# A change to a kernel

A Trainium2 kernel in Tile for eight cores. Each change is traced through the code before it is run; then its result is given, and at the end why.

## The inputs

From the reference program:

~~~python
kernel_name = 'mk_decoder_preln_d1_seqx_r8_994773'
~~~

The reference program's inputs, by name, type and shape, before any split over the cores:

~~~text
x: bfloat16 [32, 128, 128]
ctx_1024: bfloat16 [32, 128, 128]
L0_attn_w_in: bfloat16 [384, 128]
L0_attn_b_in: bfloat16 [384]
L0_attn_w_out: bfloat16 [128, 128]
L0_attn_b_out: bfloat16 [128]
L0_xattn_wq: bfloat16 [1024, 128]
L0_xattn_wk: bfloat16 [1024, 128]
L0_xattn_wv: bfloat16 [1024, 128]
L0_xattn_wo: bfloat16 [128, 1024]
L0_ffn_up: bfloat16 [8, 256, 128]
L0_ffn_gate: bfloat16 [8, 256, 128]
L0_ffn_down: bfloat16 [8, 128, 256]
L0_ffn_router: bfloat16 [8, 128]
L0_ffn_w_up_s: bfloat16 [256, 128]
L0_ffn_w_gate_s: bfloat16 [256, 128]
L0_ffn_w_down_s: bfloat16 [128, 256]
~~~

## The kernel

This version passes the check below. Lines that stand in the diff are not repeated here, as marked.

~~~python
import ml_dtypes
import numpy as np
from concourse import bass, mybir
from concourse.libnrt import (
    PhysicalAddress,
    get_dma_mask_from_physical,
    physical_to_logical_core_id,
)
BF = mybir.dt.bfloat16
H16 = mybir.dt.float16
F = mybir.dt.float32
AF = mybir.ActivationFunctionType
ALU = mybir.AluOpType
AX = mybir.AxisListType
ET = mybir.EngineType
G8 = [list(range(8))]
ALL = ("core_a", "core_b", "hbm")
ACT_SET = "natural_log_exp_and_others"
def input_shard_spec():
    return {
        "x": (ALL, None, None),
        "ctx_1024": (ALL, None, None),
        "L0_xattn_wq": (ALL, None),
        "L0_xattn_wk": (ALL, None),
        "L0_xattn_wv": (ALL, None),
        "L0_xattn_wo": (None, ALL),
        "L0_ffn_up": (ALL, None, None),
        "L0_ffn_gate": (ALL, None, None),
        "L0_ffn_down": (ALL, None, None),
        "L0_ffn_w_up_s": (ALL, None),
        "L0_ffn_w_gate_s": (ALL, None),
# ... lines 32 to 38 stand in the diff
    sin = np.tile(np.sin(ang), (4, 1))
    eye = np.eye(128)
    c16 = np.concatenate([eye, cos, sin, -sin], 1).astype(np.float16)
    pk, pq = pos[:, None], pos[None, :]
    mask = np.where((pk <= pq) & (pk >= pq - 32), 0.0, -1e30)
# ... lines 44 to 50 stand in the diff
    nc = tc.nc
    c16_np, cbf_np, c32_np = _tables()
# ... lines 53 to 73 stand in the diff
        nc.sync.dma_start(out=c16[:], in_=c16_d[:])
# ... lines 75 to 94 stand in the diff
        nc.sync.dma_start(out=wraw2[:, 4:6, :], in_=ins["L0_ffn_down"].rearrange("e c (k h) -> c (e k) h", k=2))
        wsraw = T("wsraw", [32, 2, 128], BF)
        nc.sync.dma_start(out=wsraw[:, 0, :], in_=ins["L0_ffn_w_up_s"][:, :])
        nc.sync.dma_start(out=wsraw[:, 1, :], in_=ins["L0_ffn_w_gate_s"][:, :])
        wds_raw = T("wds_raw", [128, 2, 128], BF)
# ... lines 100 to 413 stand in the diff
~~~

## The check

Each version is built for the chip and then run in the instruction-level simulator with its race detector on. The run must end, and the outputs must be finite and agree with the reference within bounds. A version can fail by a data race, a semaphore race, a deadlock, NaN or inf, wrong values, a read of memory that it has not written, or a refusal by the build. The simulator fills memory that was never written with NaN and refuses most reads of bytes that still belong to an earlier tile. Tile gives a tile its slot at its first write; tiles of one tag take their slots in the order in which the code first writes them, while other ready work may be reordered; a deadlock over slots is found when the kernel is built. The race detector takes semaphore waits and drains, with what follows from them, as order. Queue order serves between TensorE's matmuls and transposes, except in the row-tile case below; on another engine it does not order a compute instruction's write after an earlier compute instruction's read, whatever the distance. It also counts as data races, when nothing orders them, two engines on one PSUM bank and 32-partition quadrant, reads included; two matmuls from different row tiles of one tiling mode into one bank and quadrant; and two Pool instructions in which different Q7 cores both read or both write the same 16 partitions, the cores being counted from each operand's start partition. A wait on an engine's compute instruction covers its earlier compute instructions. Most reads of SBUF or PSUM bytes last written under another tensor's name are refused, padding included.

## Change 1, to the kernel above

~~~diff
--- before.py
+++ after.py
@@ -32,7 +32,7 @@
     }
 def _tables():
     tau = np.arange(128)
-    pos = 4 * (tau % 32) + tau // 32
+    pos = 2 * (tau % 64) + tau // 64
     f = 1.0 / 10000.0 ** (np.arange(0, 64, 2, dtype=np.float32) / 64)
     ang = (pos[None, :].astype(np.float32) * f[:, None]).astype(np.float32)
     cos = np.tile(np.cos(ang), (4, 1))
@@ -44,7 +44,7 @@
     cbf = np.concatenate([eye, mask], 1).astype(ml_dtypes.bfloat16)
     head_of = (np.arange(128) // 8) % 4
     qmask = (head_of[:, None] == np.arange(4)[None, :]).astype(np.float32)
-    desc = np.tile(np.arange(8, 0, -1, dtype=np.float32), (128, 4))
+    desc = np.tile(np.arange(8, 0, -1, dtype=np.float32), (128, 2))
     c32 = np.concatenate([qmask, desc], 1).astype(np.float32)
     return c16, cbf, c32
 def kernel(tc, ins, outs):
@@ -53,21 +53,22 @@
     c16_d = nc.inline_tensor(c16_np, name="c16")
     cbf_d = nc.inline_tensor(cbf_np, name="cbf")
     c32_d = nc.inline_tensor(c32_np, name="c32")
+    HF = range(2)
     with (
         tc.sbuf_pool(name="sb", bufs=1) as sb,
         tc.psum_pool(name="pr", bufs=1) as pr,
-        tc.psum_pool(name="pbig", bufs=2) as pbig,
-        tc.psum_pool(name="psm", bufs=3) as psm,
+        tc.psum_pool(name="ps", bufs=7) as psp,
     ):
-        def T(name, shape, dt):
-            return sb.tile(shape, dt, name=name)
-        def big():
-            return pbig.tile([128, 2, 512], F, name="big")
-        def sm(shape, dt):
-            return psm.tile(shape, dt, name="sm")
+        def T(name, shape, dt, bufs=None):
+            return sb.tile(shape, dt, name=name) if bufs is None else sb.tile(shape, dt, name=name, bufs=bufs)
+        def P(shape, dt=F):
+            return psp.tile(shape, dt, name="ps")
         nc.scalar.preload_act_table_set(ACT_SET)
-        x = T("x", [128, 4, 128], BF)
-        nc.sync.dma_start(out=x[:], in_=ins["x"].rearrange("b t c -> (b t) c").rearrange("(p j) c -> p j c", j=4))
+        def halves(src):
+            return src.rearrange("b t c -> (b t) c").rearrange("(h p j) c -> h p j c", h=2, j=2)
+        x = T("x", [128, 2, 2, 128], BF)
+        xs = halves(ins["x"])
+        nc.sync.dma_start(out=x[:, 0], in_=xs[0])
         cbf = T("cbf", [128, 256], BF)
         nc.scalar.dma_start(out=cbf[:], in_=cbf_d[:])
         c16 = T("c16", [128, 512], H16)
@@ -75,20 +76,21 @@
         ident = cbf[:, 0:128]
         mask = cbf[:, 128:256]
         ident16 = c16[:, 0:128]
+        win_raw = T("win_raw", [128, 4, 128], BF)
+        nc.scalar.dma_start(out=win_raw[:, 0:3, :], in_=ins["L0_attn_w_in"].rearrange("(k p) c -> p k c", p=128))
         wraw1 = T("wraw1", [128, 4, 128], BF)
         for i, n in enumerate(("L0_xattn_wq", "L0_xattn_wk", "L0_xattn_wv", "L0_xattn_wo")):
             nc.sync.dma_start(out=wraw1[:, i, :], in_=ins[n][:, :])
-        win_raw = T("win_raw", [128, 4, 128], BF)
-        nc.scalar.dma_start(out=win_raw[:, 0:3, :], in_=ins["L0_attn_w_in"].rearrange("(k p) c -> p k c", p=128))
-        nc.scalar.dma_start(out=win_raw[:, 3, :], in_=ins["L0_attn_w_out"][:, :])
-        ctx = T("ctx", [128, 4, 128], BF)
-        nc.sync.dma_start(out=ctx[:], in_=ins["ctx_1024"].rearrange("b t c -> (b t) c").rearrange("(p j) c -> p j c", j=4))
+        nc.scalar.dma_start(out=x[:, 1], in_=xs[1])
         bias = T("bias", [128, 512], BF)
         nc.gpsimd.memset(bias[:], 0.0)
-        nc.sync.dma_start(out=bias[0:1, 0:384], in_=ins["L0_attn_b_in"][:].unsqueeze(0))
+        nc.scalar.dma_start(out=bias[0:1, 0:384], in_=ins["L0_attn_b_in"][:].unsqueeze(0))
+        c32 = T("c32", [128, 20], F)
+        nc.scalar.dma_start(out=c32[:], in_=c32_d[:])
+        ctx = T("ctx", [128, 2, 2, 128], BF)
+        nc.sync.dma_start(out=ctx[:], in_=halves(ins["ctx_1024"]).rearrange("h p j c -> p h j c"))
         nc.sync.dma_start(out=bias[0:1, 384:512], in_=ins["L0_attn_b_out"][:].unsqueeze(0))
-        c32 = T("c32", [128, 36], F)
-        nc.sync.dma_start(out=c32[:], in_=c32_d[:])
+        nc.sync.dma_start(out=win_raw[:, 3, :], in_=ins["L0_attn_w_out"][:, :])
         wraw2 = T("wraw2", [128, 6, 128], BF)
         nc.sync.dma_start(out=wraw2[:, 0:2, :], in_=ins["L0_ffn_up"].rearrange("e (k p) c -> p (e k) c", p=128))
         nc.sync.dma_start(out=wraw2[:, 2:4, :], in_=ins["L0_ffn_gate"].rearrange("e (k p) c -> p (e k) c", p=128))
@@ -100,314 +102,365 @@
         nc.sync.dma_start(out=wds_raw[:], in_=ins["L0_ffn_w_down_s"].rearrange("c (k h) -> c k h", k=2))
         rt_raw = T("rt_raw", [8, 128], BF)
         nc.sync.dma_start(out=rt_raw[:], in_=ins["L0_ffn_router"][:, :])
-        ones = T("ones", [128, 512], BF)
+        ones = T("ones", [128, 256], BF)
         nc.gpsimd.memset(ones[:], 1.0)
         eps = T("eps", [128, 1], F)
         nc.gpsimd.memset(eps[:], 1e-5)
-        vh = T("vh", [128, 4, 16, 9], H16)
-        nc.gpsimd.memset(vh[:], 1.0)
-        vl = T("vl", [128, 4, 16, 9], H16)
-        nc.gpsimd.memset(vl[:], 0.0)
+        vh = [T(f"vh{h}", [128, 2, 16, 9], H16) for h in HF]
+        vl = [T(f"vl{h}", [128, 2, 16, 9], H16) for h in HF]
+        for h in HF:
+            nc.gpsimd.memset(vh[h][:], 1.0)
+            nc.gpsimd.memset(vl[h][:], 0.0)
+        vx = [T(f"vx{b}", [128, 16, 65], H16) for b in range(4)]
+        for b in range(4):
+            nc.gpsimd.memset(vx[b][:, :, 64:65], 1.0)
         w1 = T("w1", [128, 512], BF)
         wg1 = T("wg1", [128, 8, 512], BF)
-        pt = sm([128, 4, 128], BF)
-        for i in range(4):
-            nc.tensor.transpose(pt[:, i, :], wraw1[:, i, :], ident)
-        for i in range(2):
-            nc.vector.tensor_copy(
-                w1[:, i * 128:(i + 1) * 128].rearrange("c (o h f) -> c h f o", o=2, h=2),
-                pt[:, i, :].rearrange("c (h f o) -> c h f o", h=2, o=2),
-            )
-        nc.vector.tensor_copy(w1[:, 256:512], pt[:, 2:4, :].rearrange("p a b -> p (a b)"))
-        with tc.collective(replica_groups=G8, shared_outs=[wg1[:]], sems=1) as cc:
-            (recv,) = cc.sems
-            inc = cc.remote_dma_broadcast_einops(wg1[:], w1[:], remote_sem=recv, repeat="R p f -> S p R f")
-            cc.wait_inc(recv, inc, acquire=[wg1[:]])
-        def rstd_of(mv, name):
-            r = T(name, [128, 4], F)
+        w2 = T("w2", [128, 832], BF)
+        wg2 = T("wg2", [128, 8, 832], BF)
+        wl = T("wl", [128, 4, 128], BF)
+        wds = T("wds", [128, 2, 128], BF)
+        rT = T("rT", [128, 8], BF)
+        wqk = T("wqk", [128, 4, 8, 64], BF)
+        wgs = T("wgs", [128, 2, 8, 32], BF)
+        def send_weights1():
+            pt = P([128, 4, 128], BF)
+            for i in range(4):
+                nc.tensor.transpose(pt[:, i, :], wraw1[:, i, :], ident)
+            for i in range(2):
+                nc.vector.tensor_copy(
+                    w1[:, i * 128:(i + 1) * 128].rearrange("c (o h f) -> c h f o", o=2, h=2),
+                    pt[:, i, :].rearrange("c (h f o) -> c h f o", h=2, o=2),
+                )
+            nc.vector.tensor_copy(w1[:, 256:512], pt[:, 2:4, :].rearrange("p a b -> p (a b)"))
+            with tc.collective(replica_groups=G8, shared_outs=[wg1[:]], sems=1) as cc:
+                (recv,) = cc.sems
+                inc = cc.remote_dma_broadcast_einops(wg1[:], w1[:], remote_sem=recv, repeat="R p f -> S p R f")
+                cc.wait_inc(recv, inc, acquire=[wg1[:]])
+            for i in (2, 3, 0, 1):
+                nc.gpsimd.tensor_copy(wqk[:, i], wg1[:, :, i * 64:(i + 1) * 64])
+        def local_weights():
+            pt = P([128, 4, 128], BF)
+            for i in range(3):
+                nc.tensor.transpose(pt[:, i, :], win_raw[:, i, :], ident)
+            nc.scalar.copy(wl[:, 0:3], pt[:, 0:3])
+        def local_weights2():
+            pt = P([128, 128], BF)
+            nc.tensor.transpose(pt[:], win_raw[:, 3, :], ident)
+            nc.vector.tensor_copy(wl[:, 3], pt[:])
+        def send_weights2():
+            pt = P([128, 832], BF)
+            for i in range(6):
+                nc.tensor.transpose(pt[:, i * 128:(i + 1) * 128], wraw2[:, i, :], ident)
+            for i in range(2):
+                nc.tensor.transpose(pt[:, 768 + 32 * i:800 + 32 * i], wsraw[:, i, :], ident[0:32, 0:32])
+            nc.vector.tensor_copy(w2[:], pt[:])
+            with tc.collective(replica_groups=G8, shared_outs=[wg2[:]], sems=1) as cc:
+                (recv,) = cc.sems
+                inc = cc.remote_dma_broadcast_einops(wg2[:], w2[:], remote_sem=recv, repeat="R p f -> S p R f")
+                cc.wait_inc(recv, inc, acquire=[wg2[:]])
+            for i in range(2):
+                nc.gpsimd.tensor_copy(wgs[:, i], wg2[:, :, 768 + 32 * i:800 + 32 * i])
+            pt = P([128, 264], BF)
+            for i in range(2):
+                nc.tensor.transpose(pt[:, i * 128:(i + 1) * 128], wds_raw[:, i, :], ident)
+            nc.tensor.transpose(pt[:, 256:264], rt_raw[:], ident[0:8, 0:8])
+            nc.vector.tensor_copy(wds[:], pt[:, 0:256].rearrange("p (a b) -> p a b", a=2))
+            nc.vector.tensor_copy(rT[:], pt[:, 256:264])
+        def stats(src, name):
+            bs = T(name + "_bs", [128, 2, 6], F)
+            mv = T(name + "_mv", [128, 2, 2], F)
+            r = T(name + "_r", [128, 2], F)
+            for j in range(2):
+                nc.vector.bn_stats(bs[:, j, :], src[:, j, :])
+            for j in range(2):
+                nc.vector.bn_aggr(mv[:, j, :], bs[:, j, :])
             nc.scalar.activation(r[:], mv[:, :, 1], AF.Ln, bias=eps[:])
             nc.scalar.activation(r[:], r[:], AF.Exp, scale=-0.5)
-            return r
-        def stats(src, name):
-            bs = T(name + "_bs", [128, 4, 6], F)
-            mv = T(name + "_mv", [128, 4, 2], F)
-            for j in range(4):
-                nc.vector.bn_stats(bs[:, j, :], src[:, j, :])
-            for j in range(4):
-                nc.vector.bn_aggr(mv[:, j, :], bs[:, j, :])
-            return mv, rstd_of(mv, name + "_r")
-        mv1, r1 = stats(x, "ln1")
-        l1 = T("l1", [128, 4, 128], F)
-        for j in range(4):
-            nc.vector.tensor_scalar(l1[:, j, :], x[:, j, :], mv1[:, j, 0:1], r1[:, j:j + 1], ALU.subtract, ALU.mult)
-        l1h = T("l1h", [128, 4, 128], H16)
-        l1l = T("l1l", [128, 4, 128], H16)
-        nc.vector.tensor_copy(l1h[:], l1[:])
-        nc.vector.tensor_tensor(l1l[:], l1[:], l1h[:], ALU.subtract)
-        wl = T("wl", [128, 4, 128], BF)
-        pt = sm([128, 4, 128], BF)
-        for i in range(4):
-            nc.tensor.transpose(pt[:, i, :], win_raw[:, i, :], ident)
-        nc.scalar.copy(wl[:], pt[:])
-        def to_feature_major(src, dst, idt, dt, eng):
-            p = sm([128, 4, 128], dt)
-            for j in range(4):
-                nc.tensor.transpose(p[:, j, :], src[:, j, :], idt)
-            o = dst[:].rearrange("c (b j q) -> c j b q", b=4, j=4)
-            i = p[:].rearrange("c j (b q) -> c j b q", b=4)
-            if eng is nc.scalar:
-                nc.scalar.copy(o, i)
-            else:
-                eng.tensor_copy(o, i)
-        l1hT = T("l1hT", [128, 512], H16)
-        l1lT = T("l1lT", [128, 512], H16)
-        to_feature_major(l1h, l1hT, ident16, H16, nc.vector)
-        to_feature_major(l1l, l1lT, ident16, H16, nc.vector)
-        def proj(ps, w, b):
-            nc.tensor.matmul(ps, lhsT=b, rhs=ones[:], start=True, stop=False)
-            nc.tensor.matmul(ps, lhsT=w, rhs=l1hT[:], start=False, stop=False)
-            nc.tensor.matmul(ps, lhsT=w, rhs=l1lT[:], start=False, stop=True)
-        qk = big()
-        proj(qk[:, 1, :], wl[:, 1, :], bias[:, 128:256])
-        proj(qk[:, 0, :], wl[:, 0, :], bias[:, 0:128])
-        kT = T("kT", [128, 512], F)
-        q4 = T("q4", [128, 4, 4, 128], F)
-        nc.scalar.copy(kT[:], qk[:, 1, :])
-        qv = qk[:, 0, :].rearrange("e (b t) -> e b t", b=4)
-        for m in range(4):
-            if m % 2:
-                nc.scalar.activation(q4[:, :, m, :], qv, AF.Copy, scale=c32[:, m:m + 1])
-            else:
-                nc.vector.tensor_scalar(q4[:, :, m, :], qv, c32[:, m:m + 1], None, ALU.mult)
-        pv = sm([128, 4, 128], F)
-        for b in range(4):
-            bs_ = slice(b * 128, (b + 1) * 128)
-            nc.tensor.matmul(pv[:, b, :], lhsT=ones[:, 0:128], rhs=bias[:, 256:384], start=True, stop=False)
-            nc.tensor.matmul(pv[:, b, :], lhsT=l1hT[:, bs_], rhs=wl[:, 2, :], start=False, stop=False)
-            nc.tensor.matmul(pv[:, b, :], lhsT=l1lT[:, bs_], rhs=wl[:, 2, :], start=False, stop=True)
-        pvv = pv[:].rearrange("t b (h d) -> t b h d", h=16)
-        for b in range(4):
-            nc.vector.tensor_copy(vh[:, b, :, 0:8], pvv[:, b])
-            nc.vector.tensor_tensor(vl[:, b, :, 0:8], pvv[:, b], vh[:, b, :, 0:8], ALU.subtract)
-        res = pr.tile([128, 4, 128], F, name="res")
-        resf = res[:].rearrange("p j c -> p (j c)")
-        nc.tensor.matmul(resf, lhsT=ident, rhs=x[:].rearrange("p j c -> p (j c)"), start=True, stop=False)
-        nc.tensor.matmul(resf, lhsT=ident16, rhs=l1h[:].rearrange("p j c -> p (j c)"), start=False, stop=False)
-        nc.tensor.matmul(resf, lhsT=ident16, rhs=l1l[:].rearrange("p j c -> p (j c)"), start=False, stop=False)
-        nc.tensor.matmul(resf, lhsT=ones[:, 0:128], rhs=bias[:, 384:512].unsqueeze(1).to_broadcast([128, 4, 128]), start=False, stop=True)
-        pself = T("pself", [128, 4, 4, 4, 128], BF)
-        rec1 = T("rec1", [128, 4, 16], F)
-        o1 = T("o1", [128, 4, 128], H16)
-        oT = T("oT", [128, 512], H16)
+            return mv, r
+        def apply_ln(dst, src, mv, r):
+            for j in range(2):
+                nc.vector.tensor_scalar(dst[:, j, :], src[:, j, :], mv[:, j, 0:1], r[:, j:j + 1], ALU.subtract, ALU.mult)
+        def bjq(a):
+            return a.rearrange("c (b j q) -> c j b q", b=2, j=2)
+        res = pr.tile([128, 2, 2, 128], F, name="res")
+        def res_init():
+            rf = res[:].rearrange("p h j c -> p (h j c)")
+            nc.tensor.matmul(rf, lhsT=ident, rhs=x[:].rearrange("p h j c -> p (h j c)"), start=True, stop=False)
+            nc.tensor.matmul(rf, lhsT=ones[:, 0:128], rhs=bias[:, 384:512].unsqueeze(1).to_broadcast([128, 4, 128]), start=False, stop=True)
+        lT = [T(f"lT{h}", [128, 2, 256], H16) for h in HF]
+        kT = [T(f"kT{h}", [128, 256], F) for h in HF]
+        q4t = [T(f"q4t{h}", [128, 2, 4, 128], F) for h in HF]
+        oT = [T(f"oT{h}", [128, 256], H16) for h in HF]
+        ln1 = {}
+        def self_ln(h):
+            xh = x[:, h]
+            mv, r = stats(xh, f"ln1_{h}")
+            l1 = T(f"l1_{h}", [128, 2, 128], F)
+            apply_ln(l1, xh, mv, r)
+            lhl = T(f"lhl{h}", [128, 2, 2, 128], H16)
+            nc.vector.tensor_copy(lhl[:, 0], l1[:])
+            nc.vector.tensor_tensor(lhl[:, 1], l1[:], lhl[:, 0], ALU.subtract)
+            pt = P([128, 2, 2, 128], H16)
+            for i in range(2):
+                for j in range(2):
+                    nc.tensor.transpose(pt[:, i, j, :], lhl[:, i, j, :], ident16)
+            nc.vector.tensor_copy(bjq(lT[h][:, 0]), pt[:, 0].rearrange("c j (b q) -> c j b q", b=2))
+            nc.scalar.copy(bjq(lT[h][:, 1]), pt[:, 1].rearrange("c j (b q) -> c j b q", b=2))
+            ln1[h] = lhl
+        def self_proj(h):
+            qk = P([128, 2, 256])
+            for i in (1, 0):
+                nc.tensor.matmul(qk[:, i], lhsT=bias[:, 128 * i:128 * i + 128], rhs=ones[:], start=True, stop=False)
+                nc.tensor.matmul(qk[:, i], lhsT=wl[:, i], rhs=lT[h][:, 0], start=False, stop=False)
+                nc.tensor.matmul(qk[:, i], lhsT=wl[:, i], rhs=lT[h][:, 1], start=False, stop=True)
+            nc.scalar.copy(kT[h][:], qk[:, 1])
+            qv = qk[:, 0].rearrange("e (b t) -> e b t", b=2)
+            for m in range(4):
+                if m % 2:
+                    nc.scalar.activation(q4t[h][:, :, m, :], qv, AF.Copy, scale=c32[:, m:m + 1])
+                else:
+                    nc.vector.tensor_scalar(q4t[h][:, :, m, :], qv, c32[:, m:m + 1], None, ALU.mult)
+            pv = P([128, 2, 128])
+            for b in range(2):
+                bs_ = slice(b * 128, (b + 1) * 128)
+                nc.tensor.matmul(pv[:, b], lhsT=ones[:, 0:128], rhs=bias[:, 256:384], start=True, stop=False)
+                nc.tensor.matmul(pv[:, b], lhsT=lT[h][:, 0, bs_], rhs=wl[:, 2], start=False, stop=False)
+                nc.tensor.matmul(pv[:, b], lhsT=lT[h][:, 1, bs_], rhs=wl[:, 2], start=False, stop=True)
+            pvv = pv[:].rearrange("t b (h d) -> t b h d", h=16)
+            nc.vector.tensor_copy(vh[h][:, :, :, 0:8], pvv)
+            nc.vector.tensor_tensor(vl[h][:, :, :, 0:8], pvv, vh[h][:, :, :, 0:8], ALU.subtract)
+            rf = res[:, h].rearrange("p j c -> p (j c)")
+            for i in range(2):
+                nc.tensor.matmul(rf, lhsT=ident16, rhs=ln1[h][:, i].rearrange("p j c -> p (j c)"), start=False, stop=True, skip_group_check=True)
         isq = float(8 ** -0.5)
-        for b in range(4):
-            bs_ = slice(b * 128, (b + 1) * 128)
-            for gp in range(2):
-                s = big()
-                for gg in range(2):
-                    g = gp * 2 + gg
+        rec1 = T("rec1", [128, 2, 32], F)
+        rec2 = T("rec2", [128, 4, 4, 4], F)
+        def self_attn(h):
+            ps = {}
+            for b in range(2):
+                bs_ = slice(b * 128, (b + 1) * 128)
+                for g in range(4):
                     gs = slice(32 * g, 32 * g + 32)
-                    nc.tensor.matmul(s[:, gg, :], lhsT=kT[gs, bs_], rhs=q4[gs, b].rearrange("e m t -> e (m t)"), start=True, stop=True, tile_position=(32 * g, 0))
-                nc.scalar.activation(pself[:, b, 2 * gp:2 * gp + 2].rearrange("k g m t -> k g (m t)"), s[:], AF.Exp, scale=isq)
-            o = sm([128, 16, 9], F)
-            for h in range(16):
-                lt = pself[:, b, h // 4, h % 4, :]
-                nc.tensor.matmul(o[:, h, :], lhsT=lt, rhs=vh[:, b, h, :], start=True, stop=False)
-                nc.tensor.matmul(o[:, h, :], lhsT=lt, rhs=vl[:, b, h, :], start=False, stop=True)
-            nc.vector.reciprocal(rec1[:, b, :], o[:, :, 8])
-            nc.vector.tensor_tensor(o1[:, b, :].rearrange("q (h d) -> q h d", h=16), o[:, :, 0:8], rec1[:, b, :].unsqueeze(2).to_broadcast([128, 16, 8]), ALU.mult)
-            pt = sm([128, 128], H16)
-            nc.tensor.transpose(pt[:], o1[:, b, :], ident16)
-            nc.vector.tensor_copy(oT[:].rearrange("d (j b q) -> d j b q", b=4, j=4)[:, :, b, :], pt[:].rearrange("d (j q) -> d j q", j=4))
-        for j in range(4):
-            nc.tensor.matmul(res[:, j, :], lhsT=oT[:, j * 128:(j + 1) * 128], rhs=wl[:, 3, :], start=False, stop=True, skip_group_check=True)
-        ctxT = T("ctxT", [128, 512], BF)
-        to_feature_major(ctx, ctxT, ident, BF, nc.vector)
-        cosb = c16[:, 128:256].unsqueeze(1).to_broadcast([128, 4, 128])
-        sinb = c16[:, 256:384].unsqueeze(1).to_broadcast([128, 4, 128])
-        nsinb = c16[:, 384:512].unsqueeze(1).to_broadcast([128, 4, 128])
-        wqk = T("wqk", [128, 4, 8, 64], BF)
-        for i in (2, 3, 0, 1):
-            nc.gpsimd.tensor_copy(wqk[:, i], wg1[:, :, i * 64:(i + 1) * 64])
-        def wcols(off, grp, eo):
-            return wqk[:, off // 64 + eo, 2 * grp:2 * grp + 2, :].rearrange("c r f -> c (r f)")
-        ke = T("ke", [128, 4, 512], H16)
-        ko = T("ko", [128, 4, 512], H16)
-        for grp in range(4):
-            kp = big()
+                    s = P([128, 512])
+                    nc.tensor.matmul(s[:], lhsT=kT[h][gs, bs_], rhs=q4t[h][gs, b].rearrange("e m t -> e (m t)"), start=True, stop=True, tile_position=(32 * g, 0))
+                    ps[b, g] = T("pself", [128, 4, 128], BF, bufs=8)
+                    nc.scalar.activation(ps[b, g][:].rearrange("k m t -> k (m t)"), s[:], AF.Exp, scale=isq)
+            o = P([128, 2, 16, 9])
+            for b in range(2):
+                for hd in range(16):
+                    lt = ps[b, hd // 4][:, hd % 4, :]
+                    nc.tensor.matmul(o[:, b, hd, :], lhsT=lt, rhs=vh[h][:, b, hd, :], start=True, stop=False)
+                    nc.tensor.matmul(o[:, b, hd, :], lhsT=lt, rhs=vl[h][:, b, hd, :], start=False, stop=True)
+            ov = o[:].rearrange("q b h d -> q (b h) d")
+            nc.vector.reciprocal(rec1[:, h], ov[:, :, 8])
+            o1 = T(f"o1_{h}", [128, 2, 128], H16)
+            nc.vector.tensor_tensor(o1[:].rearrange("q b (h d) -> q (b h) d", h=16), ov[:, :, 0:8], rec1[:, h].unsqueeze(2).to_broadcast([128, 32, 8]), ALU.mult)
+            pt = P([128, 2, 128], H16)
+            for b in range(2):
+                nc.tensor.transpose(pt[:, b], o1[:, b], ident16)
+            nc.vector.tensor_copy(oT[h][:].rearrange("d (j b q) -> d b j q", b=2, j=2), pt[:].rearrange("d b (j q) -> d b j q", j=2))
+            for j in range(2):
+                nc.tensor.matmul(res[:, h, j], lhsT=oT[h][:, j * 128:(j + 1) * 128], rhs=wl[:, 3], start=False, stop=True, skip_group_check=True)
+        ctxT = T("ctxT", [128, 2, 256], BF)
+        kx = [T(f"kx{g}", [128, 2, 512], H16) for g in range(4)]
+        def wcols(kq, grp, eo):
+            return wqk[:, 2 * kq + eo, 2 * grp:2 * grp + 2, :].rearrange("c r f -> c (r f)")
+        def ctx_T():
+            pt = P([128, 2, 2, 128], BF)
+            for h in HF:
+                for j in range(2):
+                    nc.tensor.transpose(pt[:, h, j], ctx[:, h, j], ident)
+            for h in HF:
+                nc.vector.tensor_copy(bjq(ctxT[:, h]), pt[:, h].rearrange("c j (b q) -> c j b q", b=2))
+        ctxf = ctxT[:].rearrange("c h t -> c (h t)")
+        cos4 = c16[:, 128:256].unsqueeze(1).to_broadcast([128, 4, 128])
+        sin4 = c16[:, 256:384].unsqueeze(1).to_broadcast([128, 4, 128])
+        nsin4 = c16[:, 384:512].unsqueeze(1).to_broadcast([128, 4, 128])
+        v4 = lambda a: a.rearrange("p (b t) -> p b t", b=4)
+        def keys(grp):
+            kr = T("kr", [128, 2, 512], H16, bufs=2)
             for eo in range(2):
-                nc.tensor.matmul(kp[:, eo, :], lhsT=wcols(128, grp, eo), rhs=ctxT[:], start=True, stop=True)
-            kr = sb.tile([128, 2, 512], H16, name="kr", bufs=2)
-            nc.scalar.copy(kr[:], kp[:])
-            pr4 = sb.tile([128, 4, 512], H16, name="pr4", bufs=2)
-            v4 = lambda a: a.rearrange("p (b t) -> p b t", b=4)
-            nc.vector.tensor_tensor(v4(pr4[:, 0, :]), v4(kr[:, 0, :]), cosb, ALU.mult)
-            nc.vector.tensor_tensor(v4(pr4[:, 1, :]), v4(kr[:, 1, :]), nsinb, ALU.mult)
-            nc.vector.tensor_tensor(v4(pr4[:, 2, :]), v4(kr[:, 0, :]), sinb, ALU.mult)
-            nc.vector.tensor_tensor(v4(pr4[:, 3, :]), v4(kr[:, 1, :]), cosb, ALU.mult)
-            nc.gpsimd.tensor_tensor(ke[:, grp, :], pr4[:, 0, :], pr4[:, 1, :], ALU.add)
-            nc.gpsimd.tensor_tensor(ko[:, grp, :], pr4[:, 2, :], pr4[:, 3, :], ALU.add)
-        vx = T("vx", [128, 4, 1024], H16)
-        for b in range(4):
-            vp = big()
+                kp = P([128, 512])
+                nc.tensor.matmul(kp[:], lhsT=wcols(1, grp, eo), rhs=ctxf, start=True, stop=True)
+                nc.scalar.copy(kr[:, eo], kp[:])
+            kc = T("kc", [128, 2, 512], H16, bufs=2)
+            ks = T("ks", [128, 2, 512], H16, bufs=2)
+            nc.vector.tensor_tensor(v4(kc[:, 0]), v4(kr[:, 0]), cos4, ALU.mult)
+            nc.vector.tensor_tensor(v4(kc[:, 1]), v4(kr[:, 1]), cos4, ALU.mult)
+            nc.vector.tensor_tensor(v4(ks[:, 1]), v4(kr[:, 0]), sin4, ALU.mult)
+            nc.vector.tensor_tensor(v4(ks[:, 0]), v4(kr[:, 1]), nsin4, ALU.mult)
+            nc.gpsimd.tensor_tensor(kx[grp][:], kc[:], ks[:], ALU.add)
+        def values(b):
             for hf in range(2):
-                nc.tensor.matmul(vp[:, hf, :], lhsT=ctxT[:, b * 128:(b + 1) * 128], rhs=wg1[:, 4 * hf:4 * hf + 4, 256:384], start=True, stop=True)
-            nc.scalar.copy(vx[:, b, :], vp[:].rearrange("k a e -> k (a e)"))
-        w2 = T("w2", [128, 832], BF)
-        wg2 = T("wg2", [128, 8, 832], BF)
-        pt = sm([128, 832], BF)
-        for i in range(6):
-            nc.tensor.transpose(pt[:, i * 128:(i + 1) * 128], wraw2[:, i, :], ident)
-        for i in range(2):
-            nc.tensor.transpose(pt[:, 768 + 32 * i:800 + 32 * i], wsraw[:, i, :], ident[0:32, 0:32])
-        nc.vector.tensor_copy(w2[:], pt[:])
-        with tc.collective(replica_groups=G8, shared_outs=[wg2[:]], sems=1) as cc:
-            (recv,) = cc.sems
-            inc = cc.remote_dma_broadcast_einops(wg2[:], w2[:], remote_sem=recv, repeat="R p f -> S p R f")
-            cc.wait_inc(recv, inc, acquire=[wg2[:]])
-        wgs = T("wgs", [128, 2, 8, 32], BF)
-        for i in range(2):
-            nc.gpsimd.tensor_copy(wgs[:, i], wg2[:, :, 768 + 32 * i:800 + 32 * i])
-        wds = T("wds", [128, 2, 128], BF)
-        rT = T("rT", [128, 8], BF)
-        pt = sm([128, 264], BF)
-        for i in range(2):
-            nc.tensor.transpose(pt[:, i * 128:(i + 1) * 128], wds_raw[:, i, :], ident)
-        nc.tensor.transpose(pt[:, 256:264], rt_raw[:], ident[0:8, 0:8])
-        nc.vector.tensor_copy(wds[:], pt[:, 0:256].rearrange("p (a b) -> p a b", a=2))
-        nc.vector.tensor_copy(rT[:], pt[:, 256:264])
-        mv2, r2 = stats(res, "ln2")
-        l2 = T("l2", [128, 4, 128], H16)
-        for j in range(4):
-            nc.vector.tensor_scalar(l2[:, j, :], res[:, j, :], mv2[:, j, 0:1], r2[:, j:j + 1], ALU.subtract, ALU.mult)
-        l2T = T("l2T", [128, 512], H16)
-        to_feature_major(l2, l2T, ident16, H16, nc.vector)
-        q1e = T("q1e", [128, 4, 512], H16)
-        q2e = T("q2e", [128, 4, 512], H16)
-        q1o = T("q1o", [128, 4, 512], H16)
-        q2o = T("q2o", [128, 4, 512], H16)
-        for grp in range(4):
-            qp = big()
-            for eo in range(2):
-                nc.tensor.matmul(qp[:, eo, :], lhsT=wcols(0, grp, eo), rhs=l2T[:], start=True, stop=True)
-            qr = sb.tile([128, 2, 512], H16, name="qr", bufs=2)
-            nc.scalar.copy(qr[:], qp[:])
-            v4 = lambda a: a.rearrange("p (b t) -> p b t", b=4)
-            nc.vector.tensor_tensor(v4(q1e[:, grp, :]), v4(qr[:, 0, :]), cosb, ALU.mult)
-            nc.vector.tensor_tensor(v4(q2e[:, grp, :]), v4(qr[:, 0, :]), sinb, ALU.mult)
-            nc.vector.tensor_tensor(v4(q1o[:, grp, :]), v4(qr[:, 1, :]), cosb, ALU.mult)
-            nc.vector.tensor_tensor(v4(q2o[:, grp, :]), v4(qr[:, 1, :]), nsinb, ALU.mult)
-        oxT = T("oxT", [128, 8, 512], H16)
-        rec2 = T("rec2", [128, 4, 2, 8], F)
+                vp = P([128, 512])
+                nc.tensor.matmul(vp[:], lhsT=ctxf[:, b * 128:(b + 1) * 128], rhs=wg1[:, 4 * hf:4 * hf + 4, 256:384], start=True, stop=True)
+                nc.scalar.copy(vx[b][:, 8 * hf:8 * hf + 8, 0:64], vp[:].rearrange("k (a e) -> k a e", e=64))
+        q1 = [[T(f"q1_{h}_{g}", [128, 2, 256], H16) for g in range(4)] for h in HF]
+        q2 = [[T(f"q2_{h}_{g}", [128, 2, 256], H16) for g in range(4)] for h in HF]
+        l2T = [T(f"l2T{h}", [128, 256], H16) for h in HF]
+        def x_ln(h):
+            mv, r = stats(res[:, h], f"ln2_{h}")
+            l2 = T(f"l2_{h}", [128, 2, 128], H16)
+            apply_ln(l2, res[:, h], mv, r)
+            pt = P([128, 2, 128], H16)
+            for j in range(2):
+                nc.tensor.transpose(pt[:, j], l2[:, j], ident16)
+            nc.vector.tensor_copy(bjq(l2T[h][:]), pt[:].rearrange("c j (b q) -> c j b q", b=2))
+        cos22 = c16[:, 128:256].unsqueeze(1).to_broadcast([128, 4, 128])
+        sin22 = c16[:, 256:512].rearrange("p (o t) -> p o t", o=2).unsqueeze(2).to_broadcast([128, 2, 2, 128])
+        def queries(h):
+            for grp in range(4):
+                qp = P([128, 2, 256])
+                for eo in range(2):
+                    nc.tensor.matmul(qp[:, eo], lhsT=wcols(0, grp, eo), rhs=l2T[h][:], start=True, stop=True)
+                qr = T("qr", [128, 2, 256], H16, bufs=3)
+                nc.scalar.copy(qr[:], qp[:])
+                nc.vector.tensor_tensor(q1[h][grp][:].rearrange("p o (b t) -> p (o b) t", b=2), qr[:].rearrange("p o (b t) -> p (o b) t", b=2), cos22, ALU.mult)
+                nc.vector.tensor_tensor(q2[h][grp][:].rearrange("p o (b t) -> p o b t", b=2), qr[:].rearrange("p o (b t) -> p o b t", b=2), sin22, ALU.mult)
+        oxT = [T(f"oxT{h}", [128, 8, 256], H16) for h in HF]
         mask4 = mask.unsqueeze(1).to_broadcast([128, 4, 128])
-        for b in range(4):
-            bs_ = slice(b * 128, (b + 1) * 128)
-            for gp in range(2):
-                s = big()
-                for gg in range(2):
-                    nc.tensor.matmul(s[:, gg, :].rearrange("k (a t) -> k a t", a=4), lhsT=ident, rhs=mask4, start=True, stop=False, skip_group_check=True)
+        def cross_attn(h):
+            for b in range(2):
+                qs = slice(b * 128, (b + 1) * 128)
+                ks_ = slice((2 * h + b) * 128, (2 * h + b + 1) * 128)
+                s = [P([128, 512]) for g in range(4)]
+                for g in range(4):
+                    nc.tensor.matmul(s[g][:].rearrange("k (a t) -> k a t", a=4), lhsT=ident, rhs=mask4, start=True, stop=False, skip_group_check=True)
                 for grp in range(4):
-                    for i, (kk, qq) in enumerate(((ke, q1e), (ke, q2o), (ko, q2e), (ko, q1o))):
-                        for gg in range(2):
-                            g = gp * 2 + gg
+                    for i in range(4):
+                        keo = i // 2
+                        q, qeo = ((q1, 0), (q2, 1), (q2, 0), (q1, 1))[i]
+                        for g in range(4):
                             gs = slice(32 * g, 32 * g + 32)
-                            nc.tensor.matmul(s[:, gg, grp * 128:(grp + 1) * 128], lhsT=kk[gs, grp, bs_], rhs=qq[gs, grp, bs_], start=False, stop=(i == 3), tile_position=(32 * g, 0), skip_group_check=True)
-                px = sb.tile([128, 2, 4, 128], BF, name="px", bufs=3)
-                nc.scalar.activation(px[:].rearrange("k g a t -> k g (a t)"), s[:], AF.Exp, scale=0.125)
-                o = sm([128, 4, 2, 64], F)
-                su = sm([128, 4, 2], F)
-                for grp in range(4):
-                    for gg in range(2):
-                        h = 4 * grp + 2 * gp + gg
-                        nc.tensor.matmul(o[:, grp, gg, :], lhsT=px[:, gg, grp, :], rhs=vx[:, b, h * 64:(h + 1) * 64], start=True, stop=True)
-                        nc.tensor.matmul(su[:, grp, gg:gg + 1], lhsT=px[:, gg, grp, :], rhs=ones[:, 0:1], start=True, stop=True)
-                rc = rec2[:, b, gp, :]
-                nc.vector.reciprocal(rc, su[:].rearrange("q a g -> q (a g)"))
-                o2 = sb.tile([128, 8, 64], H16, name="o2", bufs=2)
-                nc.vector.tensor_tensor(o2[:], o[:].rearrange("q a g d -> q (a g) d"), rc.unsqueeze(2).to_broadcast([128, 8, 64]), ALU.mult)
-                pt = sm([128, 4, 128], H16)
-                for grp in range(4):
-                    nc.tensor.transpose(pt[:, grp, :], o2[:, 2 * grp:2 * grp + 2, :].rearrange("q a d -> q (a d)"), ident16)
-                for grp in range(4):
-                    nc.vector.tensor_copy(oxT[:, 2 * grp + gp, :].rearrange("d (j b q) -> d j b q", b=4, j=4)[:, :, b, :], pt[:, grp, :].rearrange("d (j q) -> d j q", j=4))
-        for j in range(4):
-            for r in range(8):
-                nc.tensor.matmul(res[:, j, :], lhsT=oxT[:, r, j * 128:(j + 1) * 128], rhs=wg1[:, r, 384:512], start=False, stop=True, skip_group_check=True)
-        mv3, r3 = stats(res, "ln3")
-        l3 = T("l3", [128, 4, 128], H16)
-        for j in range(4):
-            nc.vector.tensor_scalar(l3[:, j, :], res[:, j, :], mv3[:, j, 0:1], r3[:, j:j + 1], ALU.subtract, ALU.mult)
-        nc.scalar.preload_act_table_set("silu_and_others")
-        l3T = T("l3T", [128, 512], H16)
-        pt = sm([128, 4, 128], H16)
-        for j in range(4):
-            nc.tensor.transpose(pt[:, j, :], l3[:, j, :], ident16)
-        nc.vector.tensor_copy(l3T[:], pt[:].rearrange("c j p -> c (j p)"))
-        lg = sm([128, 4, 8], F)
-        for j in range(4):
-            nc.tensor.matmul(lg[:, j, :], lhsT=l3T[:, j * 128:(j + 1) * 128], rhs=rT[:], start=True, stop=True)
-        mx = T("mx", [128, 4], F)
-        eq = T("eq", [128, 4, 8], F)
-        oh = T("oh", [128, 4, 8], BF)
-        desc = c32[:, 4:36].rearrange("p (j e) -> p j e", j=4)
-        nc.vector.tensor_reduce(mx[:], lg[:], AX.X, ALU.max)
-        nc.vector.tensor_tensor(eq[:], lg[:], mx[:].unsqueeze(2).to_broadcast([128, 4, 8]), ALU.is_ge)
-        nc.vector.tensor_tensor(eq[:], eq[:], desc, ALU.mult)
-        nc.vector.tensor_reduce(mx[:], eq[:], AX.X, ALU.max)
-        nc.vector.tensor_tensor(oh[:], eq[:], mx[:].unsqueeze(2).to_broadcast([128, 4, 8]), ALU.is_equal)
-        ohb = T("ohb", [128, 8, 512], BF)
-        xm = T("xm", [128, 8, 512], BF)
-        for ep in range(4):
-            pb = big()
-            for ee in range(2):
-                for j in range(4):
-                    nc.tensor.matmul(pb[:, ee, j * 128:(j + 1) * 128], lhsT=oh[:, j, 2 * ep + ee:2 * ep + ee + 1].to_broadcast([128, 128]), rhs=ident, start=True, stop=True)
-            nc.scalar.copy(ohb[:, 2 * ep:2 * ep + 2, :], pb[:])
-            nc.vector.tensor_tensor(xm[:, 2 * ep:2 * ep + 2, :], ohb[:, 2 * ep:2 * ep + 2, :], l3T[:].unsqueeze(1).to_broadcast([128, 2, 512]), ALU.mult)
-        hs = T("hs", [128, 2, 512], BF)
-        he = T("he", [128, 2, 512], BF)
-        hm = T("hm", [128, 2, 8, 512], BF)
-        def down(lhs, wdn):
-            for j in range(4):
-                nc.tensor.matmul(res[:, j, :], lhsT=lhs[:, j * 128:(j + 1) * 128], rhs=wdn, start=False, stop=True, skip_group_check=True)
-        for k in range(2):
-            ug = big()
-            for i in range(2):
-                nc.tensor.matmul(ug[:, i, :], lhsT=wgs[:, i, 4 * k:4 * k + 4, :].rearrange("c r f -> c (r f)"), rhs=l3T[:], start=True, stop=True)
-            sg = sb.tile([128, 512], BF, name="sg", bufs=2)
-            nc.scalar.activation(sg[:], ug[:, 1, :], AF.Silu)
-            nc.vector.tensor_tensor(hs[:, k, :], ug[:, 0, :], sg[:], ALU.mult)
-            down(hs[:, k, :], wds[:, k, :])
-        for k in range(2):
-            ug = big()
-            for e in range(8):
+                            nc.tensor.matmul(s[g][:, grp * 128:(grp + 1) * 128], lhsT=kx[grp][gs, keo, ks_], rhs=q[h][grp][gs, qeo, qs], start=False, stop=(i == 3), tile_position=(32 * g, 0), skip_group_check=True)
+                o2 = T("o2", [128, 4, 2, 2, 64], H16, bufs=2)
+                for g in range(4):
+                    px = T("px", [128, 4, 128], BF, bufs=6)
+                    nc.scalar.activation(px[:].rearrange("k a t -> k (a t)"), s[g][:], AF.Exp, scale=0.125)
+                    o = P([128, 4, 65])
+                    for grp in range(4):
+                        nc.tensor.matmul(o[:, grp, :], lhsT=px[:, grp, :], rhs=vx[2 * h + b][:, 4 * grp + g, :], start=True, stop=True)
+                    rc = rec2[:, 2 * h + b, g, :]
+                    nc.vector.reciprocal(rc, o[:, :, 64])
+                    nc.vector.tensor_tensor(o2[:, :, g // 2, g % 2, :], o[:, :, 0:64], rc.unsqueeze(2).to_broadcast([128, 4, 64]), ALU.mult)
+                pt = P([128, 8, 128], H16)
+                of = o2[:].rearrange("q a c d e -> q (a c) (d e)")
+                for r in range(8):
+                    nc.tensor.transpose(pt[:, r], of[:, r], ident16)
+                nc.vector.tensor_copy(oxT[h][:].rearrange("d r (j b q) -> d r j b q", b=2, j=2)[:, :, :, b, :], pt[:].rearrange("d r (j q) -> d r j q", j=2))
+            for j in range(2):
+                for r in range(8):
+                    nc.tensor.matmul(res[:, h, j], lhsT=oxT[h][:, r, j * 128:(j + 1) * 128], rhs=wg1[:, r, 384:512], start=False, stop=True, skip_group_check=True)
+        l3T = [T(f"l3T{h}", [128, 256], H16) for h in HF]
+        ohb = [T(f"ohb{h}", [128, 8, 256], BF) for h in HF]
+        xm = [T(f"xm{h}", [128, 8, 256], BF) for h in HF]
+        mx = [T(f"mx{h}", [128, 2], F) for h in HF]
+        def route(h):
+            mv, r = stats(res[:, h], f"ln3_{h}")
+            l3 = T(f"l3_{h}", [128, 2, 128], H16)
+            apply_ln(l3, res[:, h], mv, r)
+            pt = P([128, 2, 128], H16)
+            for j in range(2):
+                nc.tensor.transpose(pt[:, j], l3[:, j], ident16)
+            nc.vector.tensor_copy(l3T[h][:], pt[:].rearrange("c j p -> c (j p)"))
+            lg = P([128, 2, 8])
+            for j in range(2):
+                nc.tensor.matmul(lg[:, j], lhsT=l3T[h][:, j * 128:(j + 1) * 128], rhs=rT[:], start=True, stop=True)
+            eq = T(f"eq{h}", [128, 2, 8], F)
+            oh = T(f"oh{h}", [128, 2, 8], BF)
+            desc = c32[:, 4:20].rearrange("p (j e) -> p j e", j=2)
+            nc.vector.tensor_reduce(mx[h][:], lg[:], AX.X, ALU.max)
+            nc.vector.tensor_tensor(eq[:], lg[:], mx[h][:].unsqueeze(2).to_broadcast([128, 2, 8]), ALU.is_ge)
+            nc.vector.tensor_tensor(eq[:], eq[:], desc, ALU.mult)
+            nc.vector.tensor_reduce(mx[h][:], eq[:], AX.X, ALU.max)
+            nc.vector.tensor_tensor(oh[:], eq[:], mx[h][:].unsqueeze(2).to_broadcast([128, 2, 8]), ALU.is_equal)
+            for ep in range(4):
+                pb = P([128, 2, 256])
+                for ee in range(2):
+                    for j in range(2):
+                        nc.tensor.matmul(pb[:, ee, j * 128:(j + 1) * 128], lhsT=oh[:, j, 2 * ep + ee:2 * ep + ee + 1].to_broadcast([128, 128]), rhs=ident, start=True, stop=True)
+                nc.scalar.copy(ohb[h][:, 2 * ep:2 * ep + 2, :], pb[:])
+                nc.vector.tensor_tensor(xm[h][:, 2 * ep:2 * ep + 2, :], ohb[h][:, 2 * ep:2 * ep + 2, :], l3T[h][:].unsqueeze(1).to_broadcast([128, 2, 256]), ALU.mult)
+        def ffn(h):
+            def down(lhs, wdn):
+                for j in range(2):
+                    nc.tensor.matmul(res[:, h, j], lhsT=lhs[:, j * 128:(j + 1) * 128], rhs=wdn, start=False, stop=True, skip_group_check=True)
+            for k in range(2):
+                ug = P([128, 2, 256])
                 for i in range(2):
-                    nc.tensor.matmul(ug[:, i, :], lhsT=wg2[:, e, 256 * i + 128 * k:256 * i + 128 * k + 128], rhs=xm[:, e, :], start=(e == 0), stop=(e == 7))
-            sg = sb.tile([128, 512], BF, name="sg", bufs=2)
-            nc.scalar.activation(sg[:], ug[:, 1, :], AF.Silu)
-            nc.vector.tensor_tensor(he[:, k, :], ug[:, 0, :], sg[:], ALU.mult)
-            for e4 in range(2):
-                es = slice(4 * e4, 4 * e4 + 4)
-                nc.vector.tensor_tensor(hm[:, k, es, :], ohb[:, es, :], he[:, k, :].unsqueeze(1).to_broadcast([128, 4, 512]), ALU.mult)
-                for e in range(4 * e4, 4 * e4 + 4):
-                    down(hm[:, k, e, :], wg2[:, e, 512 + 128 * k:640 + 128 * k])
-        fin = T("fin", [128, 512], BF)
-        land = T("land", [128, 8, 512], BF)
-        nc.scalar.copy(fin[:], resf)
-        ov = outs[0].rearrange("b t c -> (b t) c").rearrange("(r p j) c -> p r (j c)", r=8, p=128)
-        with tc.collective(replica_groups=G8, shared_outs=[land[:]], sems=1) as cc:
-            (recv,) = cc.sems
-            for arm in tc.SwitchCoreId([ET.Pool, ET.SP], n=128):
-                r = arm.logical % 8
-                base = arm.pa.phys // 8 * 8
-                chip = range(base, base + 8)
-                (root,) = [q for q in chip if physical_to_logical_core_id(q, arm.node_id_4) == arm.logical - r]
-                if r == 0:
-                    cc.wait_entry_barrier(synchronizes=[land[:]])
-                    n = sum(get_dma_mask_from_physical(q, root).bit_count() for q in chip if q != root)
-                    cc.wait_inc(recv, n, acquire=[land[:]])
-                    nc.sync.dma_start(out=ov[:, 0, :], in_=fin[:])
-                    nc.sync.dma_start(out=ov[:, 1:8, :], in_=land[:, 1:8, :])
-                else:
-                    pa = PhysicalAddress.from_phys(root, node_id=arm.node_id_4)
-                    cc.remote_dma(land[:, r, :], fin[:], remote_sem=recv, pid=pa.pnc, routing_id=pa.rid, dma_engine_mask=get_dma_mask_from_physical(arm.pa.phys, root))
+                    nc.tensor.matmul(ug[:, i], lhsT=wgs[:, i, 4 * k:4 * k + 4, :].rearrange("c r f -> c (r f)"), rhs=l3T[h][:], start=True, stop=True)
+                sg = T("sg", [128, 256], BF, bufs=3)
+                nc.scalar.activation(sg[:], ug[:, 1], AF.Silu)
+                hs = T("hs", [128, 256], BF, bufs=3)
+                nc.vector.tensor_tensor(hs[:], ug[:, 0], sg[:], ALU.mult)
+                down(hs[:], wds[:, k])
+            for k in range(2):
+                ug = P([128, 2, 256])
+                for i in range(2):
+                    for e in range(8):
+                        nc.tensor.matmul(ug[:, i], lhsT=wg2[:, e, 256 * i + 128 * k:256 * i + 128 * k + 128], rhs=xm[h][:, e], start=(e == 0), stop=(e == 7))
+                sg = T("sg", [128, 256], BF, bufs=3)
+                nc.scalar.activation(sg[:], ug[:, 1], AF.Silu)
+                he = T("he", [128, 256], BF, bufs=3)
+                nc.vector.tensor_tensor(he[:], ug[:, 0], sg[:], ALU.mult)
+                hm = T("hm", [128, 8, 256], BF, bufs=2)
+                nc.vector.tensor_tensor(hm[:], ohb[h][:], he[:].unsqueeze(1).to_broadcast([128, 8, 256]), ALU.mult)
+                for e in range(8):
+                    down(hm[:, e], wg2[:, e, 512 + 128 * k:640 + 128 * k])
+        land = [T(f"land{h}", [128, 8, 256], BF) for h in HF]
+        ov = outs[0].rearrange("b t c -> (b t) c").rearrange("(r h p j) c -> h p r (j c)", r=8, h=2, j=2)
+        def send(h):
+            fin = T(f"fin{h}", [128, 256], BF)
+            nc.scalar.copy(fin[:], res[:, h].rearrange("p j c -> p (j c)"))
+            with tc.collective(replica_groups=G8, shared_outs=[land[h][:]], sems=1) as cc:
+                (recv,) = cc.sems
+                for arm in tc.SwitchCoreId([ET.Pool, ET.SP], n=128):
+                    r = arm.logical % 8
+                    base = arm.pa.phys // 8 * 8
+                    chip = range(base, base + 8)
+                    (root,) = [q for q in chip if physical_to_logical_core_id(q, arm.node_id_4) == arm.logical - r]
+                    if r == 0:
+                        cc.wait_entry_barrier(synchronizes=[land[h][:]])
+                        n = sum(get_dma_mask_from_physical(q, root).bit_count() for q in chip if q != root)
+                        cc.wait_inc(recv, n, acquire=[land[h][:]])
+                        nc.sync.dma_start(out=ov[h, :, 0, :], in_=fin[:])
+                        nc.sync.dma_start(out=ov[h, :, 1:8, :], in_=land[h][:, 1:8, :])
+                    else:
+                        pa = PhysicalAddress.from_phys(root, node_id=arm.node_id_4)
+                        cc.remote_dma(land[h][:, r, :], fin[:], remote_sem=recv, pid=pa.pnc, routing_id=pa.rid, dma_engine_mask=get_dma_mask_from_physical(arm.pa.phys, root))
+        self_ln(0)
+        local_weights()
+        send_weights1()
+        res_init()
+        self_proj(0)
+        self_attn(0)
+        local_weights2()
+        self_ln(1)
+        self_proj(1)
+        self_attn(1)
+        ctx_T()
+        x_ln(0)
+        for g in range(4):
+            keys(g)
+        for b in range(2):
+            values(b)
+        queries(0)
+        send_weights2()
+        cross_attn(0)
+        for b in range(2, 4):
+            values(b)
+        x_ln(1)
+        queries(1)
+        cross_attn(1)
+        route(0)
+        ffn(0)
+        route(1)
+        bad = T("bad", [1, 1], mybir.dt.int32)
+        nc.vector.tensor_copy(bad[:], mx[0][0:1, 0:1])
+        flag = nc.values_load(bad[0:1, 0:1], engines=[ET.PE, ET.DVE, ET.Activation], min_val=0, max_val=1 << 20)
+        with tc.If(flag > 65536):
+            nc.vector.memset(l3T[0][:], 0.0)
+        send(0)
+        ffn(1)
+        send(1)
~~~

### Trace

1. Hunks in order.
 - `pos` becomes `2 * (tau % 64) + tau // 64`; `desc` is tiled twice, so `c32` is 4 + 16 = 20 columns.
 - Pools: `pr` bufs=1 holding `res`, and `ps` with 7 slots under one tag replacing `pbig` and `psm`.
 - Loads: `x` and `ctx` become [128, 2, 2, 128]; DMAs move between the sync and scalar queues.
 - `vh`, `vl` and `vx` are split per half or batch; `ones` shrinks to 256 columns.
 - The body becomes functions, among them `send_weights1`, `local_weights`, `local_weights2`, `send_weights2`, `res_init`, `self_ln`, `self_proj`, `self_attn`, `ctx_T`, `keys`, `values`, `x_ln`, `queries`, `cross_attn`, `route`, `ffn`, `send`.
 - A call list at the end fixes the program order, with a `values_load` and an `If` before `send(0)`.

2. Positions. Rows are split as `(h p j)` with j=2, so partition p and index j name row 2p + j of a half of 256 rows. A half holds two batches of 128. `bjq` sends (j, p = b*64 + q) to column b*128 + j*64 + q. For tau = j*64 + q the true position is 2q + j, and the new formula gives 2*(tau % 64) + tau // 64 = 2q + j. At tau = 0, 65 and 127 it yields 0, 3 and 127. The mask and rotary tables agree with the layout.

3. PSUM space. `res` is 2*2*128*4 = 2048 bytes, one bank. Seven `ps` slots bring the total to 8 banks. The largest `ps` tiles are [128, 512] F and [128, 2, 256] F at 2048 bytes, [128, 8, 128] H16 at 2048, and [128, 832] BF at 1664. Each fits one bank.

4. Slot deadlock. In `cross_attn`, four `s` tiles are live together, and the first `o` takes its slot after the Exp of `s[0]`, with at most three `s` tiles still live. Each `s[g]` is released by its Exp, and each `o` by the multiply into `o2`; `pt` comes after those. Seven slots suffice. In `self_attn`, all eight `pself` tiles of a half stay live until the `o` matmuls, and `bufs=8` holds exactly eight; the second half's first write waits for `o` of half 0, which needs nothing from half 1. No cycle appears.

5. Row tiles in a bank. In `self_attn` each g gets its own `s = P([128, 512])`, so row tile 32g alone writes that tile. In `cross_attn`, `s[g]` receives a full-height mask matmul and then only row tile 32g. Two row tiles of one tiling mode never share an `s` tile.

6. Accumulation in `res`. `res_init` opens the whole bank with `start=True` over 512 columns, and its second matmul adds the bias. Later matmuls into `res` all have `start=False`. The PSUM page of the Trainium skill says that a matmul without the first flag adds where the bit is set, which holds here for all columns. `x[:, 1]`, read by `res_init`, is written by the scalar DMA earlier in the program.

7. Key algebra. `kc[:,0]` + `ks[:,0]` = kr0*cos − kr1*sin, and `kc[:,1]` + `ks[:,1]` = kr1*cos + kr0*sin. The four products pair key 0 with (q1, 0) and (q2, 1), and key 1 with (q2, 0) and (q1, 1). This is the old ke/ko pairing with q1e, q2o, q2e, q1o. The Pool add takes SBUF operands only.

8. Now the new split of `wl`. Who writes each of its four blocks? The old code did `nc.scalar.copy(wl[:], pt[:])` for all four before any use. The new `local_weights` runs `for i in range(3)` and then `nc.scalar.copy(wl[:, 0:3], pt[:, 0:3])`, so blocks 0, 1 and 2 are written: columns 0 to 383 of 512. Block 3, bytes 768 to 1023 of each partition, is written only by `nc.vector.tensor_copy(wl[:, 3], pt[:])` in `local_weights2`.

9. Who reads block 3? `self_attn(h)` ends with `nc.tensor.matmul(res[:, h, j], lhsT=oT[h][...], rhs=wl[:, 3], ...)` for j = 0 and 1. The call list is `self_proj(0)`, `self_attn(0)`, `local_weights2()`, `self_ln(1)`. Functions execute at the call, so the two reads for h = 0 are traced before the write of block 3.

10. Can Tile's reordering put the write first? Dependencies follow traced accesses in program order: the later write to `wl[:, 3]` is a write after a read, so it waits for those matmuls. No earlier statement writes block 3; there is no memset of `wl`, and `win_raw[:, 3, :]` is another tile. The read therefore meets unwritten bytes on every schedule. For h = 1 the block is already written, so only half 0 is hit directly.

11. What follows from it? The unwritten bytes are NaN in the simulator, so `res[:, 0]` for both j would become NaN, and `x_ln(0)` would carry it on. The first event is the read itself, before any NaN reaches an output.

12. Remaining places, briefly. `bias` is memset on all rows before its three row-0 pieces land. `vx` column 64 is memset to 1.0 and columns 0 to 63 come from `values`; `values(2)` and `values(3)` precede `cross_attn(1)`. `wds`, `rT` and `wgs` are written in `send_weights2` before `route(0)`. `ctxT` is written before `keys`, and `wqk` in `send_weights1`.

13. The `If` block. With valid data `mx[0]` holds a `desc` maximum from 1 to 8, so `flag > 65536` is false and the memset is skipped. `bad` is written by the conversion before `values_load`. It acts as an ordering device, with all real outputs still computed.

14. Weighing. Layout, banks, slots and rotary algebra close. The certain fault is the read of `wl[:, 3]` in `self_attn(0)` before `local_weights2()` writes it, on every schedule. The forecast is a read of never-written memory; NaN in `res` is the consequence and the nearest alternative report.

Verdict before the run: it reads memory that it has not written, or goes out of bounds (chance of passing: 3 in 100).

### Result

The version read memory that it had not written, or went out of bounds.

~~~text
concourse.bass_interp.WorkerFailure: Worker process crashed during simulation: 1 (exit code 1), 2 (exit code 1), 3 (exit code 1), 4 (exit code 1), 5 (exit code 1), 6 (exit code 1), 7 (exit code 1), 8 (exit code 1)
Worker 1 raised RuntimeError: Attempt to read data for sbuf tensor wl_162 (id: 32) accessed memory that's uninitialized
(The other workers' errors are in this exception's `raised`, and on stderr.)
~~~

## Trying a fix

Steps 8, 9 and 10 found it: the message's uninitialized sbuf tensor wl_162 (id: 32), read in Worker 1, is wl, whose block 3 self_attn(0) reads before local_weights2() writes it. The write must be traced first; moving that call keeps the split, and no other printed read precedes its write.

~~~diff
--- before.py
+++ after.py
@@ -435,6 +435,6 @@
         res_init()
         self_proj(0)
+        local_weights2()
         self_attn(0)
-        local_weights2()
         self_ln(1)
         self_proj(1)
~~~

With the call moved, the matmuls on wl[:, 3] follow its copy by a tracked dependency. The copy's pt takes one of seven ps slots and frees it before self_attn(0) needs it, so the slot count holds. The open risk is a fault that the early stop hid: the If block, the two final collectives or the numerics. Each reads as sound, so a pass is likely. Chance of passing: 82 in 100.

The patched version failed with a semaphore race.

~~~text
concourse.bass_interp.WorkerRaceCondition: Worker process crashed during simulation: 5 (exit code 1), 7 (exit code 1), 8 (exit code 1)
Worker 5 raised bass_rust.SemaphoreRace: core 6 (I-1746) increments semaphore 255:monotonic_255 from 50 to 52 and is ordered neither after Pool (I-1474)'s wait for it >= 48 nor after core 6 (I-1469) (incremented it to 34), core 0 (I-1469) (incremented it to 36), core 3 (I-1469) (incremented it to 38), core 7 (I-1469) (incremented it to 40), core 2 (I-1469) (incremented it to 42), core 1 (I-1469) (incremented it to 44), core 5 (I-1469) (incremented it to 46), core 4 (I-1469) (incremented it to 48), which that wait counted: on hardware it may land first and be what that wait saw instead.
(The other workers' errors are in this exception's `raised`, and on stderr.)
~~~

### A second try, on top of the first

The wl fault is gone; a second one that it hid shows. The first two collectives use 16 counts each of semaphore 255, so Pool (I-1474)'s wait for >= 48 is likely send(0)'s entry wait, counting the I-1469 signals 34 to 48; core 6's I-1746, 50 to 52, is likely a signal of send(1). After wg1 and wg2 the data pushed by all cores holds the next signals. send(0) pushes only to the root, so nothing tells core 6 that a non-root peer has passed its wait or received every signal. send(1), which the change added, set this off. Traffic back to every core or no second entry would repair it. One final collective carries both halves; fin is still filled by half.

~~~diff
--- before.py
+++ after.py
@@ -409,10 +409,11 @@
                 for e in range(8):
                     down(hm[:, e], wg2[:, e, 512 + 128 * k:640 + 128 * k])
-        land = [T(f"land{h}", [128, 8, 256], BF) for h in HF]
+        fin = T("fin", [128, 512], BF)
+        land = T("land", [128, 8, 512], BF)
         ov = outs[0].rearrange("b t c -> (b t) c").rearrange("(r h p j) c -> h p r (j c)", r=8, h=2, j=2)
-        def send(h):
-            fin = T(f"fin{h}", [128, 256], BF)
-            nc.scalar.copy(fin[:], res[:, h].rearrange("p j c -> p (j c)"))
-            with tc.collective(replica_groups=G8, shared_outs=[land[h][:]], sems=1) as cc:
+        def pack(h):
+            nc.scalar.copy(fin[:, 256 * h:256 * h + 256], res[:, h].rearrange("p j c -> p (j c)"))
+        def send():
+            with tc.collective(replica_groups=G8, shared_outs=[land[:]], sems=1) as cc:
                 (recv,) = cc.sems
                 for arm in tc.SwitchCoreId([ET.Pool, ET.SP], n=128):
@@ -422,12 +423,13 @@
                     (root,) = [q for q in chip if physical_to_logical_core_id(q, arm.node_id_4) == arm.logical - r]
                     if r == 0:
-                        cc.wait_entry_barrier(synchronizes=[land[h][:]])
+                        cc.wait_entry_barrier(synchronizes=[land[:]])
                         n = sum(get_dma_mask_from_physical(q, root).bit_count() for q in chip if q != root)
-                        cc.wait_inc(recv, n, acquire=[land[h][:]])
-                        nc.sync.dma_start(out=ov[h, :, 0, :], in_=fin[:])
-                        nc.sync.dma_start(out=ov[h, :, 1:8, :], in_=land[h][:, 1:8, :])
+                        cc.wait_inc(recv, n, acquire=[land[:]])
+                        for h in HF:
+                            nc.sync.dma_start(out=ov[h, :, 0, :], in_=fin[:, 256 * h:256 * h + 256])
+                            nc.sync.dma_start(out=ov[h, :, 1:8, :], in_=land[:, 1:8, 256 * h:256 * h + 256])
                     else:
                         pa = PhysicalAddress.from_phys(root, node_id=arm.node_id_4)
-                        cc.remote_dma(land[h][:, r, :], fin[:], remote_sem=recv, pid=pa.pnc, routing_id=pa.rid, dma_engine_mask=get_dma_mask_from_physical(arm.pa.phys, root))
+                        cc.remote_dma(land[:, r, :], fin[:], remote_sem=recv, pid=pa.pnc, routing_id=pa.rid, dma_engine_mask=get_dma_mask_from_physical(arm.pa.phys, root))
         self_ln(0)
         local_weights()
@@ -462,5 +464,6 @@
         with tc.If(flag > 65536):
             nc.vector.memset(l3T[0][:], 0.0)
-        send(0)
+        pack(0)
         ffn(1)
-        send(1)
+        pack(1)
+        send()
~~~

One gather leaves no later entry signal to race with its wait, and the remote copy again has the 512 columns of the version that passed. fin and land together take the same bytes as the two halves did, and each half's columns go to ov[h]. The count n still fits one push per peer. The risk left is where the scheduler puts the last signal now that ffn(1) precedes it, and values not yet compared. Chance of passing: 84 in 100.

The patched version passed the check.

The runs bear out that the call order of `local_weights2()` and the entry of a second final gather were the faults to mend. The first try's "Each reads as sound" was wrong for the two final collectives. The first patch was run alone and met the second fault; the second patch was run only on top of it, and the patched version was not run on a chip. Both patches cure. The patch gives up starting half 0's remote transfer before `ffn(1)`; `pack(0)` stays ahead. Another place to mend, not tried, is to keep `send(0)` and add traffic back from the root, sent after every peer's data has arrived, for which each core waits before its entry signal of `send(1)`.

## Why change 1 failed

The check requires memory to be written before most reads of it, the matmuls' reads of `wl[:, 3]` here among them, and Tile keeps program order between a read and a later write of the same bytes. Before the change, `nc.scalar.copy(wl[:], pt[:])` filled all four blocks ahead of any use.

A chip would be harmed too, by the code (not run): SBUF would hand over whatever lay there, and half 0 would get a wrong output projection without an error.

The second fault has its own rule. For a wait for at least a count, another core's increment that the wait did not count must be ordered after the wait or after the increments that it counted. Ordered after neither, it may stand in for a missing signal. The old kernel ended in a single gather, so no further entry followed it. Here the two gathers in a row, each with its own entry on semaphore 255, break this, because data goes to the root alone and the other cores hear nothing back. One gather has no such later signal.

The trace in hindsight. Steps 8 to 10 decided the first failure: block 3 has one writer, and the call order puts its first readers ahead of that writer on every schedule.

Step 12 is false in "its three row-0 pieces": `bias` receives two row-0 DMAs, columns 0 to 383 and 384 to 511. The step's conclusion is unaffected.

The numbers of steps 2, 3 and 8 recount correctly. The patched version keeps the layout and slot counts that steps 2 to 5 accepted and the `If` block of step 13, so under this check those doubts are settled.

The trace missed the second fault. Step 1 lists `send` and step 13 looks at the `If` before it, but no step asks what orders the entry signals of `send(1)` after the waits of `send(0)` on the other cores. The read of `wl` stopped the first run before that could show.

To carry over. When a one-shot load of a shared tile is split into helper functions that are called at different points, list the writer of each slice and check that its call precedes the first call that reads that slice. When one collective is split into two, check what orders each core's second entry signal after every peer's first wait, or after the signals which that wait counts; a gather sends nothing back.
